# Graph attention layer with residual, second layer norm and neighbour max pooling

A Trainium2 kernel in raw Bass, and a series of changes to it. Each change is traced through the code, then its result is given.

For 4096 nodes in 32 tiles of 128, `edge_attention` normalises `x`, projects it into `wh_table`, takes a softmax over each node's neighbours, applies an ELU and adds the input; `edge_max` then takes a maximum over neighbours of the renormalised rows in `h1_table`. The edges go through ten batches. In round k of `range(NBT + 3)`, on the tensor engine of `range(NBT + 2)`, these engines run their stages for some of the batches k down to k - 3: the tensor engine aggregates, the scalar engine does exponentials and PSUM copies, the vector engine the edge arithmetic, and GpSimd the gathers and the power for the layer norm. Rows reach `h1_table` through the staging buffer `h1b`, one batch at a time. Counting semaphores order the engines and the DMAs; each DMA adds 16 when it has landed.

## The inputs

The reference program's inputs, by name, type and shape:

~~~text
x: float32 [4096, 128]
adj: int32 [4096, 4096]
L0_gnn_W: float32 [128, 128]
L0_gnn_a: float32 [1, 4, 64]
~~~

## The kernel

This version passes the check below. Parts that the changes do not touch are left out, as marked.

~~~python
from contextlib import ExitStack
import concourse.bass as bass
from concourse import mybir
F32 = mybir.dt.float32
I32 = mybir.dt.int32
I16 = mybir.dt.int16
BF16 = mybir.dt.bfloat16
F16 = mybir.dt.float16
ALU = mybir.AluOpType
ACT = mybir.ActivationFunctionType
AX = mybir.AxisListType.X
P = 128
ALPHA = 0.2
NEG_INF = -9000000000000000.0
EPS = 1e-05
class Chain:
    def __init__(self, eng, sem, base=0):
        self.eng, self.sem, self.base, self.n = eng, sem, base, 0
    def step(self, ins):
        self.n += 1
        ins.then_inc(self.sem, 1)
        self.eng.wait_ge(self.sem, self.base + self.n)
def general_path(nc, x, adj, W, a, out):
    N, D = x.shape
    H = a.shape[1]
    HD = a.shape[2] // 2
    T = N // P
    TG = 4
    NGRP = T // TG
    WX = D + 2 * H
    x_v = x.rearrange("(t p) d -> p t d", p=P)
    out_v = out.rearrange("(t p) d -> p t d", p=P)
    with ExitStack() as top:
        def sb(name, shape, dt=F32):
            return top.enter_context(nc.sbuf_tensor(name, shape, dt))
        ps = top.enter_context(nc.psum_tensor("ps", [P, 8, 512], F32))
# ... lines 37 to 57 left out
        def layernorm(tag, load_x):
            with ExitStack() as ctx:
                def sem(name):
                    return ctx.enter_context(nc.semaphore(f"{tag}_{name}"))
# ... lines 62 to 68 left out
                def _(sp):
                    if load_x:
                        sp.dma_start(wx[:, 0:D], W).then_inc(w_in, 16)
                        sp.dma_start(abc[:, :], a.rearrange("o h k -> o (h k)").broadcast_to([P, 2 * D])).then_inc(w_in, 16)
                        sp.dma_start(xs[:, :, :], x_v).then_inc(x_in, 16)
                @block.gpsimd
                def _(pool):
                    if load_x:
                        nc.gpsimd.memset(ident[:, :], 0.0).then_inc(id0, 1)
                        pool.wait_ge(id0, 1)
                        nc.gpsimd.affine_select(out=ident[:, :], in_=ident[:, :], compare_op=ALU.not_equal, fill=1.0,
                                                base=0, pattern=[[-1, P]], channel_multiplier=1).then_inc(id1, 1)
                G = 8
                NC_ = T // G
# ... lines 83 to 113 left out
                def _(act):
                    for c in range(NC_):
                        g = slice(c * G, c * G + G)
                        act.wait_ge(centred, c + 1)
                        nc.scalar.activation(u[:, c * G * D:(c + 1) * G * D], hn[:, g, :].rearrange("p t d -> p (t d)"),
                                             ACT.Square).then_inc(sq_done, 1)
                        act.wait_ge(var_ready, c + 1)
                        nc.scalar.activation(st[:, 3, g], st[:, 2, g], ACT.Sqrt).then_inc(std_ready, 1)
                    for g in range(NGRP):
                        act.wait_ge(tr_done, g + 1)
                        nc.scalar.copy(hT[:, g * 512:(g + 1) * 512], ps[:, g % 2, :]).then_inc(hT_ready, 1)
                        if load_x:
                            act.wait_ge(mm_done, g + 1)
                            nc.scalar.copy(whx[:, g * TG:g * TG + TG, :].rearrange("p (b k) w -> p b (k w)", b=2),
                                           ps[:, 2 + 2 * (g % 2):4 + 2 * (g % 2), 0:2 * WX]).then_inc(whx_ready, 1)
                    if load_x:
                        for h in range(H):
                            for c in range(N // 512):
                                act.wait_ge(mm_done, NGRP + h * (N // 512) + c + 1)
                                nc.scalar.copy(tb[:, h, c * 512:(c + 1) * 512], ps[:, 6 + c % 2, :]).then_inc(whx_ready, 1)
                @block.tensor
                def _(pe):
                    if load_x:
                        pe.wait_ge(id1, 1)
                        pe.wait_ge(wx_ready, 3)
                    for g in range(NGRP):
                        pe.wait_ge(h_ready, g * TG // G + 1)
                        if g >= 2:
                            pe.wait_ge(hT_ready, g - 1)
                        for k in range(TG):
                            last = nc.tensor.transpose(ps[:, g % 2, k * P:(k + 1) * P], hn[:, g * TG + k, :], ident[:, :])
                        last.then_inc(tr_done, 1)
                        if load_x:
                            pe.wait_ge(hT_ready, g + 1)
                            if g >= 2:
                                pe.wait_ge(whx_ready, g - 1)
                            for k in range(TG):
                                last = nc.tensor.matmul(ps[:, 2 + 2 * (g % 2) + k // 2, (k % 2) * WX:(k % 2 + 1) * WX],
                                                        hT[:, (g * TG + k) * P:(g * TG + k + 1) * P], wx[:, :], start=True, stop=True)
                            last.then_inc(mm_done, 1)
                    if load_x:
                        for h in range(H):
                            for c in range(N // 512):
                                n = h * (N // 512) + c
                                if n >= 2:
                                    pe.wait_ge(whx_ready, NGRP + n - 1)
                                nc.tensor.matmul(ps[:, 6 + c % 2, :], wab[:, h, :], hT[:, c * 512:(c + 1) * 512],
                                                 start=True, stop=True).then_inc(mm_done, 1)
        def dense_attention():
            with ExitStack() as ctx:
                def sem(name):
                    return ctx.enter_context(nc.semaphore(f"g0_{name}"))
# ... lines 166 to 169 left out
                C = T // 4
                STEPS = 2 + H * 6 + 4
                @block.sync
                def _(sp):
                    with sp.Fori(0, T) as t:
                        sp.wait_ge(tile_done, t + 1)
                        sp.dma_start(adjt[:, :], adj[bass.ds(t * P, P), :]).then_inc(adj_in, 16)
                @block.vector
                def _(dve):
                    nc.vector.memset(hp[:, :], 0.0).then_inc(tile_done, 1)
                    dve.wait_ge(tile_done, 1)
                    with dve.Fori(0, T) as t:
# ... lines 182 to 185 left out
                        for h in range(H):
# ... lines 187 to 190 left out
                            ch.step(nc.vector.tensor_tensor(u[:, :], u[:, :], negm[:, :], ALU.add))
                            nc.vector.tensor_reduce(nmax[:, h:h + 1], u[:, :], AX, ALU.max, negate=True).then_inc(e_ready, 1)
                            dve.wait_ge(p_ready, t * H + h + 1)
                            ch.step(nc.vector.reciprocal(rinv[:, h:h + 1], rsum[:, h:h + 1]))
                            dve.wait_ge(acc_done, t * H + h + 1)
                            ch.step(nc.vector.tensor_scalar(hp[:, h * HD:(h + 1) * HD], ps[:, 4, 0:HD], rinv[:, h:h + 1], None, ALU.mult))
                        xt = xs[:, bass.ds(t, 1), :].rearrange("p o d -> p (o d)")
                        nc.vector.tensor_scalar(u[:, 0:D], hp[:, :], 0.0, None, ALU.min).then_inc(elu_in, 1)
                        dve.wait_ge(elu_out, t + 1)
                        ch.step(nc.vector.scalar_tensor_tensor(out=u[:, 0:D], in0=hp[:, :], scalar=0.0, in1=u[:, D:2 * D], op0=ALU.max, op1=ALU.add))
                        ch.step(nc.vector.tensor_scalar(u[:, 0:D], u[:, 0:D], -1.0, None, ALU.add))
                        ch.step(nc.vector.tensor_scalar(hp[:, :], xt, 1.0, None, ALU.mult))
                        ch.step(nc.vector.tensor_tensor(hp[:, :], hp[:, :], u[:, 0:D], ALU.add))
                        nc.vector.tensor_scalar(xt, hp[:, :], 1.0, None, ALU.mult).then_inc(tile_done, 1)
                        dve.wait_ge(tile_done, t + 2)
                @block.scalar
                def _(act):
                    with act.Fori(0, T) as t:
                        for h in range(H):
                            act.wait_ge(e_ready, t * H + h + 1)
                            nc.scalar.activation(u[:, :], u[:, :], ACT.Exp, bias=nmax[:, h:h + 1],
                                                 accum_out=rsum[:, h:h + 1]).then_inc(p_ready, 1)
                            for c in range(C):
                                n = h * C + c
                                act.wait_ge(pT_done, t * (H * C) + n + 1)
                                nc.scalar.copy(pT[:, n % 2, :], ps[:, n % 2, :]).then_inc(pT_ready, 1)
                        act.wait_ge(elu_in, t + 1)
                        nc.scalar.activation(u[:, D:2 * D], u[:, 0:D], ACT.Exp).then_inc(elu_out, 1)
                @block.tensor
                def _(pe):
                    with pe.Fori(0, T) as t:
                        for h in range(H):
                            pe.wait_ge(p_ready, t * H + h + 1)
                            def transposes(c):
                                n = h * C + c
                                for k in range(4):
                                    last = nc.tensor.transpose(ps[:, n % 2, k * P:(k + 1) * P],
                                                               u[:, (c * 4 + k) * P:(c * 4 + k + 1) * P], ident[:, :])
                                last.then_inc(pT_done, 1)
                            transposes(0)
                            for c in range(C):
                                n = h * C + c
                                if c + 1 < C:
                                    if n:
                                        pe.wait_ge(pT_ready, t * (H * C) + n)
                                    transposes(c + 1)
                                pe.wait_ge(pT_ready, t * (H * C) + n + 1)
                                for k in range(4):
                                    j = c * 4 + k
                                    last = nc.tensor.matmul(ps[:, 4, 0:HD], pT[:, n % 2, k * P:(k + 1) * P],
                                                            whx[:, j, h * HD:(h + 1) * HD], start=(j == 0), stop=(j == T - 1))
                            last.then_inc(acc_done, 1)
        def dense_max():
            with ExitStack() as ctx:
                def sem(name):
                    return ctx.enter_context(nc.semaphore(f"g1_{name}"))
                NB = 4
# ... lines 248 to 252 left out
                def _(sp):
                    with sp.Fori(0, N // NB) as i:
                        for b in range(NB):
                            sp.wait_ge(copied, i * NB + NB)
                            sp.dma_start(tb[:, b, :].bitcast(I32), adj[bass.ds(i * NB + b, 1), :].broadcast_to([P, N])).then_inc(mask_in[b], 16)
                    sp.wait_ge(summed, T)
                    sp.dma_start(out_v, hn[:, :, :]).then_inc(out_done, 16)
                    sp.wait_ge(out_done, 16)
                @block.vector
                def _(dve):
                    nc.vector.memset(pooled[:, 0:NB], 0.0).then_inc(copied, NB)
                    dve.wait_ge(copied, NB)
                    with dve.Fori(0, N // NB) as i:
                        for b in range(NB):
                            dve.wait_ge(mask_in[b], i * 16 + 16)
                            nc.vector.memset(pooled[:, NB:NB + 1], 0.0)
                            nc.vector.tensor_tensor_reduce(out=u[:, :], in0=hT[:, :], in1=tb[:, b, :].bitcast(I32), scale=1.0, scalar=0.0,
                                                           op0=ALU.mult, op1=ALU.max, accum_out=pooled[:, b:b + 1]).then_inc(row_done, 1)
                            dve.wait_ge(row_done, i * NB + b + 1)
                        nc.vector.tensor_scalar(outT[:, bass.ds(i * NB, NB)], pooled[:, 0:NB], 1.0, None, ALU.mult).then_inc(copied, NB)
                        dve.wait_ge(copied, i * NB + 2 * NB)
                    for t in range(T):
                        dve.wait_ge(tr_done, t + 1)
                        nc.vector.tensor_tensor(hn[:, t, :], ps[:, t % 4, 0:D], xs[:, t, :], ALU.add).then_inc(summed, 1)
                @block.tensor
                def _(pe):
                    pe.wait_ge(copied, N + NB)
                    for t in range(T):
                        if t >= 4:
                            pe.wait_ge(summed, t - 3)
                        nc.tensor.transpose(ps[:, t % 4, 0:P], outT[:, t * P:(t + 1) * P], ident[:, :]).then_inc(tr_done, 1)
        layernorm("ln0", True)
        dense_attention()
        layernorm("ln1", False)
        dense_max()
ROW_GROUPS = [(0, 4, False), (4, 10, True), (10, 32, True)]
def tile_rows(table, t0, t1):
    pieces = []
    for a, b, strided in ROW_GROUPS:
        lo, hi = max(a, t0), min(b, t1)
        if lo < hi:
            rows = table[a * P:b * P, :].rearrange("(p g) d -> p g d" if strided else "(g p) d -> p g d", p=P)
            pieces.append((slice(lo, hi), rows[:, lo - a:hi - a, :]))
    return pieces
def edge_batches(tiles):
    blocks = {1: 11, 2: 8, 3: 7}
    def unit(t):
        b = blocks.get(t, 5 if t < 10 else 3)
        return (t, 0, 1, 24 if t < 4 else 16, 8 if t < 4 else 4 if t < 10 else 2, b)
    hubs = [(0, r, 8, 32, 4, 3) for r in range(8)]
    cuts = [1, 2, 4, 7, 10, 16, 22, 28, tiles]
    return [hubs[0:4], hubs[4:8]] + [[unit(t) for t in range(a, b)] for a, b in zip(cuts, cuts[1:])]
def flat(unit):
    return unit[2] == 1 and unit[3] == 8 * unit[4]
BITS = 8
BIG = 1e30
WORD = 2.0 ** -25
class Plan:
    def __init__(self, tiles):
        self.batches = edge_batches(tiles)
        self.units = [u for b in self.batches for u in b]
        self.n, self.nb = len(self.units), len(self.batches)
        self.unit0, self.size, self.at, self.block0, self.free_after = [], [], [], [], []
        self.off = []
# ... lines 317 to 352 left out
    def whole(self, k):
        return [] if k == 0 or not 0 <= k < self.nb else [0, 1] if k == 1 else [k]
    def tiles(self, k):
        return sorted({u[0] for j in self.whole(k) for u in self.batches[j]})
def edge_path(nc, x, adj, W, a, out, top, missed):
    N, D = x.shape
    H = a.shape[1]
    HD = a.shape[2] // 2
    T = N // P
    WX = D + 2 * H
    C = N // BITS
    plan = Plan(T)
    RING = plan.ring
    NV, NB, NBT = plan.n, plan.blocks, plan.nb
    MAXB = max(g[5] for g in plan.units)
    NA = 6
    NN = 2
    wh_table = nc.dram_tensor("wh_table", [N, WX], F32).ap()
    h1_table = nc.dram_tensor("h1_table", [N, D], F32).ap()
    def sb(name, shape, dt=F32):
        return top.enter_context(nc.sbuf_tensor(name, shape, dt))
    ps = top.enter_context(nc.psum_tensor("psf", [P, 8, 512], F32))
# ... lines 375 to 383 left out
    def edge_attention():
      with ExitStack() as ctx:
        def sbl(name, shape, dt=F32):
            return ctx.enter_context(nc.sbuf_tensor(name, shape, dt))
        def sem(name):
            return ctx.enter_context(nc.semaphore(name))
        U = max(len(b) for b in plan.batches)
        XW = max(len(b) * plan.wide(k) for k, b in enumerate(plan.batches))
        SK = max(sum(u[5] for u in b) * b[0][3] for b in plan.batches)
        UK = max(len(b) * b[0][3] for b in plan.batches)
        SIZE = max(plan.size)
        adjt = sbl("adjf", [P, NA, N // 2], I32)
        Rm = sbl("Rm", [P, RING, P], BF16)
        OQ = sbl("OQ", [P, RING, P])
        G = sbl("G", [P, RING, WX])
# ... lines 399 to 413 left out
        X = sbl("X", [P, 2, XW])
# ... lines 415 to 475 left out
        ag_ready = sem("ag_ready")
        hp_ready, ex_ready, var1_ready, rstd1_ready = sem("hp_ready"), sem("ex_ready"), sem("var1_ready"), sem("rstd1_ready")
        h1_ready, h1_stored = sem("h1_ready"), sem("h1_stored")
        block = ctx.enter_context(nc.Block("edges0"))
        oq_n = [0]
        for k in range(NBT):
            oq_n.append(oq_n[-1] + -(-plan.size[k] // 8))
        gat_need, tot = [], [0, 0]
        for k in range(NBT):
            tot[k % 2] += 16 * plan.size[k]
            gat_need.append(tot[k % 2])
        NWH = sum(len(tile_rows(wh_table, t, t + 4)) for t in range(0, T, 4))
        POINTS = 4
        POOL_LN = T // 8 - 1
        NCONST = 1 + BITS + 8 + 1
        TAKE = [3, 4, 4, 4, 4, 4, 4, 4]
        TAKE += [T - 1 - sum(TAKE)]
        def taken(k, j):
            if k < 0:
                return plan.last[0] + 1
            part = TAKE[k] * (j + 1) // POINTS if k < len(TAKE) and (k or j >= 2) else 0
            tiles = sum(TAKE[:k]) + part
            return plan.last[min(tiles, T - 1)] + 1
        def words_done(k, j):
            return max([t for t in range(T) if plan.last[t] < taken(k, j)], default=-1)
        def words_free(k, j):
            return min(words_done(k, j) + 2, T - 1)
        assert all(taken(k, POINTS - 2) >= plan.unit0[k + 1] + len(plan.batches[k + 1]) for k in range(NBT - 1))
        @block.sync
        def _(sp):
            sp.dma_start(wx[:, 0:D], W).then_inc(w_in, 16)
            sp.dma_start(abc[:, :], a.rearrange("o h k -> o (h k)").broadcast_to([P, 2 * D])).then_inc(w_in, 16)
            def load_adj(m):
                if m >= NA:
                    sp.wait_ge(packed, (m - NA) // 2 + 1)
                t, c = m // 2, (m % 2) * (N // 2)
                (_, rows), = tile_rows(adj, t, t + 1)
                sp.dma_start(adjt[:, m % NA, :], rows[:, 0, c:c + N // 2]).then_inc(adj_in[m % NA], 16)
            for c in range(4):
                for ts, rows in tile_rows(x, c * T // 4, (c + 1) * T // 4):
                    sp.dma_start(xs[:, ts, :], rows).then_inc(x_in[c], 16)
                if c in (1, 2):
                    load_adj(c - 1)
            for m in range(2, 2 * T):
                load_adj(m)
        @block.gpsimd
        def _(pool):
# ... lines 523 to 529 left out
            ch.step(nc.gpsimd.iota(cnum[:, :], pattern=[[1, C]], base=0, channel_multiplier=0,
                                   allow_small_or_imprecise_dtypes=True))
            nc.gpsimd.tensor_scalar(cnum[:, :], cnum[:, :], 2.0 ** -12, None, ALU.mult).then_inc(consts, 1)
            nc.gpsimd.memset(ones_b[:, :], 2.0 ** -13).then_inc(consts, 1)
            nc.gpsimd.iota(qpos[:, :], pattern=[[P, MAXB]], base=0, channel_multiplier=1,
                           allow_small_or_imprecise_dtypes=True).then_inc(consts, 1)
            nc.gpsimd.iota(iota[:, :], pattern=[[1, P]], base=1, channel_multiplier=0,
                           allow_small_or_imprecise_dtypes=True).then_inc(consts, 1)
            nc.gpsimd.iota(iota2[:, :], pattern=[[2, MAXB * P]], base=1, channel_multiplier=0,
                           allow_small_or_imprecise_dtypes=True).then_inc(consts, 1)
            nc.gpsimd.iota(slots[:, :], pattern=[[1, 32]], base=0, channel_multiplier=0,
                           allow_small_or_imprecise_dtypes=True).then_inc(consts, 1)
            nc.gpsimd.iota(rown[:, :], pattern=[[0, 1]], base=1, channel_multiplier=1,
                           allow_small_or_imprecise_dtypes=True).then_inc(consts, 1)
            nc.gpsimd.memset(avg[:, :], 1.0 / N).then_inc(consts, 1)
            ch.step(nc.gpsimd.memset(tri[:, :], 1.0))
# ... lines 546 to 555 left out
            for g in range(1, T // 4):
# ... lines 557 to 559 left out
                pool.wait_ge(summed, g)
            pool.wait_ge(wh_stored, 16 * NWH)
            for k in range(NBT + 3):
                tl = plan.tiles(k - 3)
                if tl:
                    pool.wait_ge(var1_ready, 2 * (k - 3))
                    g = slice(tl[0], tl[-1] + 1)
                    ch.step(nc.gpsimd.tensor_tensor(rstd[:, g], veps[:, g], half[:, g], ALU.pow))
                    nc.gpsimd.tensor_tensor(bias[:, g], bias[:, g], rstd[:, g], ALU.mult).then_inc(rstd1_ready, 1)
                if k < NBT:
                    pool.wait_ge(idx_ready, k + 1)
                    if plan.free_after[k] >= 0:
                        pool.wait_ge(agg_done, plan.tiles(plan.free_after[k])[-1] + 1)
                    for b in range(plan.size[k]):
                        n = plan.block0[k] + b
# ... lines 575 to 578 left out
        def _(act):
# ... lines 580 to 590 left out
            def store_wh(g):
                act.wait_ge(whx_ready, 4 * g + 4)
                for ts, rows in tile_rows(wh_table, 4 * g, 4 * g + 4):
                    act.dma_start(rows, whx[:, ts, :]).then_inc(wh_stored, 16)
            for g in range(T // 4 + 1):
                if g < T // 4:
# ... lines 597 to 607 left out
            def sum_words_to(last):
                nonlocal summed_to
                while summed_to < min(last, T - 1):
                    summed_to += 1
                    sum_words(summed_to)
# ... lines 613 to 620 left out
            def distances(k):
                for u in range(len(plan.batches[k])):
                    n, B = plan.unit0[k] + u, plan.batches[k][u][5]
                    act.wait_ge(mid_ready, k + 1)
                    if n >= NN:
                        act.wait_ge(r_ready, n - NN + 1)
                    nc.scalar.activation(near[:, n % NN, 0:B * P], iota2[:, 0:B * P], ACT.Abs, bias=mid[:, u:u + 1], scale=0.5).then_inc(near_ready, 1)
            def one_hots(k):
                for j in range(0, plan.size[k], 8):
# ... lines 630 to 641 left out
            def elus(k):
                tl = plan.tiles(k)
                if tl:
                    act.wait_ge(hp_ready, k)
                    nc.scalar.activation(ex[:, 0:len(tl), :], hp[:, 0:len(tl), :], ACT.Exp).then_inc(ex_ready, 1)
            def sums_out(k):
                for j, t in enumerate(plan.tiles(k)):
                    act.wait_ge(agg_done, t + 1)
                    if k - 1 >= 1:
                        act.wait_ge(hp_ready, k - 1)
                    nc.scalar.copy(ag[:, j, :], ps[:, 6 + t % 2, 0:D + H]).then_inc(ag_ready, 1)
            def h1_out(f):
                tl = plan.tiles(f)
                if tl:
                    act.wait_ge(rstd1_ready, f)
                    if f >= 2:
                        act.wait_ge(h1_stored, 16 * (f - 1))
                    for j, t in enumerate(tl):
                        nc.scalar.activation(h1b[:, j, :], xs[:, t, :], ACT.Relu, bias=bias[:, t:t + 1],
                                             scale=rstd[:, t:t + 1]).then_inc(h1_ready, 1)
                    act.wait_ge(h1_ready, tl[-1] + 1)
                    (_, rows), = tile_rows(h1_table, tl[0], tl[-1] + 1)
                    act.dma_start(rows, h1b[:, 0:len(tl), :]).then_inc(h1_stored, 16)
            sum_words_to(words_done(-1, POINTS - 1))
            for k in range(NBT + 3):
                elus(k - 3)
                diagonals(k - 2)
                if k < NBT:
                    distances(k)
                sum_words_to(words_done(k, 0))
                exponentials(k - 2)
                if k < NBT:
                    one_hots(k)
                sum_words_to(words_done(k, 1))
                if k == 1:
                    act.wait_ge(wh_stored, 16 * NWH)
                    act.wait_ge(mean_done, 1)
                    nc.scalar.copy(mwh[:, 0:D], ps[:, 7, 0:D]).then_inc(mean_ready, 1)
                sums_out(k - 2)
                sum_words_to(words_done(k, 2))
                h1_out(k - 3)
                sum_words_to(words_done(k, 3))
            act.wait_ge(h1_stored, 16 * (NBT - 1))
        @block.tensor
        def _(pe):
            def pack(t):
                if t >= 2:
                    pe.wait_ge(words_summed, t - 1)
                o = ps[:, t % 2, :]
                for k in range(BITS):
                    m = 2 * t + k // 4
                    if k % 4 == 0:
                        pe.wait_ge(adj_in[m % NA], 16 * (m // NA + 1))
                    bits = adjt[:, m % NA, (k % 4) * C:(k % 4 + 1) * C].bitcast(F16).rearrange("p (c h) -> p c h", h=2)[:, :, 0]
                    nc.tensor.matmul(o, packw[:, k, :], bits, start=(k == 0), stop=False)
                nc.tensor.matmul(o, ones_b[:, :], cnum[:, :], start=False, stop=True).then_inc(packed, 1)
            def means():
                pe.wait_ge(summed, T // 4 - 1)
                for k in range(4):
                    last = nc.tensor.matmul(ps[:, 7, 0:D], avg[:, :], whsum[:, k, :], start=(k == 0), stop=(k == 3))
                last.then_inc(mean_done, 1)
# ... lines 703 to 729 left out
            packs = 0
            def pack_to(last):
                nonlocal packs
                while packs < last:
                    packs += 1
                    pack(packs)
            def offsets(k):
# ... lines 737 to 740 left out
                Xk = X[:, k % 2, 0:nu * plan.wide(k)].rearrange("p (u w) -> p u w", u=nu)
                nc.tensor.matmul(ps[:, 2, 512 - nu:512], tri[:, :], Xk[:, :, K + 1], start=True, stop=True).then_inc(off_done, 1)
            def max_back(k):
                if plan.whole(k):
# ... lines 745 to 754 left out
            def select(k):
                W_ = plan.wide(k)
# ... lines 757 to 767 left out
            def turn(k):
                for j in range(0, plan.size[k], 8):
# ... lines 770 to 774 left out
                                                   Rm[:, plan.at[k] + b, :], identb[:, :])
                    last.then_inc(oqt_done, 1)
            def scores_by_row(j):
                Kj = plan.batches[j][0][3]
                pe.wait_ge(e2_ready, j + 1)
                pe.wait_ge(oq_ready, oq_n[j + 1])
                for u, unit in enumerate(plan.batches[j]):
                    for b in range(unit[5]):
                        o = plan.off[j][u] + b
                        last = nc.tensor.matmul(ps[:, 4, u * Kj * H:(u + 1) * Kj * H], OQ[:, plan.at[j] + o, :],
                                                E2[:, o * Kj * H:(o + 1) * Kj * H], start=(b == 0), stop=(b == unit[5] - 1))
                last.then_inc(rowe_done, 1)
            def aggregate(k):
                tl = plan.tiles(k)
                for t in tl:
                    pe.wait_ge(g_ready, t + 1)
                    if t >= 2:
                        pe.wait_ge(ag_ready, t - 1)
                    blocks = [plan.at[j] + plan.off[j][u] + b for j in plan.whole(k)
                              for u, unit in enumerate(plan.batches[j]) if unit[0] == t for b in range(unit[5])]
                    for n, b in enumerate(blocks):
                        nc.tensor.matmul(ps[:, 6 + t % 2, 0:D + H], OQ[:, b, :], G[:, b, 0:D + H], start=(n == 0), stop=False)
                    if t == 0:
                        pe.wait_ge(mean_ready, 2)
                    pe.wait_ge(dnone_ready, t + 1)
                    nc.tensor.matmul(ps[:, 6 + t % 2, 0:D + H], dnone[:, t - tl[0], :], mwh[:, :], start=False, stop=True).then_inc(agg_done, 1)
            for k in range(NBT + 2):
                if k < NBT:
                    offsets(k)
                max_back(k - 2)
                if k < NBT:
                    select(k)
                    turn(k)
                if k == 0:
                    means()
                pack_to(words_free(k, 0))
                pack_to(words_free(k, 1))
                aggregate(k - 2)
                pack_to(words_free(k, 2))
                if 0 <= k - 1 < NBT:
                    scores_by_row(k - 1)
                pack_to(words_free(k, 3))
        @block.vector
        def _(dve):
            ch = Chain(dve, chain)
            step = ch.step
            V = nc.vector
            def mark(ins):
                ch.n += 1
                ins.then_inc(chain, 1)
                return ch.n
            def need(n):
                dve.wait_ge(chain, n)
            def apart(ins):
                n = mark(ins)
                yield
                need(n)
            def together(*stages):
                stages = list(stages)
                while stages:
                    stages = [st for st in stages if next(st, True) is None]
# ... lines 836 to 838 left out
            for k in range(BITS):
                V.tensor_scalar(packw[:, k, :], ident[:, :], float(1 << (8 + k)), None, ALU.mult).then_inc(packw_ready, 1)
            V.tensor_copy(identb[:, :], ident[:, :]).then_inc(packw_ready, 1)
            dve.wait_ge(w_in, 32)
# ... lines 843 to 849 left out
            for c in range(4):
                dve.wait_ge(x_in[c], 16 * len(tile_rows(x, c * T // 4, (c + 1) * T // 4)))
                ts = range(c * T // 4, (c + 1) * T // 4)
                for t in ts:
# ... lines 854 to 858 left out
                g = slice(ts[0], ts[-1] + 1)
                V.tensor_scalar(veps[:, g], agg[:, g, 1], EPS, None, ALU.add).then_inc(var0_ready, 1)
                for t in ts[POOL_LN:]:
                    last = V.tensor_scalar(hn[:, t, :], xs[:, t, :], agg[:, t, 0:1], 0.0, ALU.subtract, ALU.max)
# ... lines 863 to 933 left out
            def rows_of_edges(k):
# ... lines 935 to 954 left out
                if plan.free_after[k] >= 0:
                    dve.wait_ge(agg_done, plan.tiles(plan.free_after[k])[-1] + 1)
                yield
                need(n)
# ... lines 959 to 961 left out
                for u in range(nu):
                    B = batch[u][5]
# ... lines 964 to 1010 left out
            def scores(k):
                K, S = plan.batches[k][0][3], plan.size[k]
# ... lines 1013 to 1018 left out
                V.tensor_tensor(E2[:, 0:S * K * H].rearrange("p (b k h) -> p b k h", b=S, k=K), eqk, ek, ALU.mult
                                ).then_inc(e2_ready, 1)
            def maxima(k):
                tl = plan.tiles(k)
                if tl:
                    g = slice(tl[0], tl[-1] + 1)
                    dve.wait_ge(words_summed, tl[-1] + 1)
                    V.tensor_scalar(none[:, g], sums[:, g], C * (C - 1) / 2 * WORD, None, ALU.is_le).then_inc(none_ready, 1)
                batch = plan.batches[k]
                nu, K = len(batch), batch[0][3]
                vk = valid[:, k % 3, 0:nu * K]
                yield from apart(V.tensor_scalar(vk, vk, -1.0, BIG, ALU.add, ALU.mult))
                dve.wait_ge(rowe_done, k + 1)
                emk = em[:, 0:nu * K, :]
                yield from apart(V.tensor_tensor(emk, ps[:, 4, 0:nu * K * H].rearrange("p (k h) -> p k h", h=H), spread(vk, nu * K, H), ALU.add))
# ... lines 1034 to 1045 left out
            def less_max(k):
                dve.wait_ge(mback_done, k)
                n0 = 0
                for j in plan.whole(k):
                    S = plan.size[j]
# ... lines 1051 to 1053 left out
                    yield from apart(V.tensor_tensor(dq[:, at, :], e[:, at, :], dq[:, at, :], ALU.subtract))
                    V.tensor_scalar(dq[:, at, :], dq[:, at, :], 0.0, None, ALU.min).then_inc(d_ready, 1)
                    n0 += S
            def weigh(k):
                for j in plan.whole(k):
                    dve.wait_ge(p_ready, j + 1)
                    for u, unit in enumerate(plan.batches[j]):
# ... lines 1061 to 1067 left out
                        yield
            def finish(k):
                tl = plan.tiles(k)
                nt = len(tl)
                g = slice(tl[0], tl[-1] + 1)
                dve.wait_ge(ag_ready, tl[-1] + 1)
                yield from apart(V.reciprocal(den[:, 0:nt, :], ag[:, 0:nt, D:D + H]))
                V.tensor_tensor(hp[:, 0:nt, :].rearrange("p t (h d) -> p t h d", h=H),
                                ag[:, 0:nt, 0:D].rearrange("p t (h d) -> p t h d", h=H),
                                den[:, 0:nt, :].rearrange("p t (h o) -> p t h o", o=1).broadcast_to([P, nt, H, HD]),
                                ALU.mult).then_inc(hp_ready, 1)
                dve.wait_ge(hp_ready, k)
                yield from apart(V.scalar_tensor_tensor(out=xs[:, g, :].rearrange("p t d -> p (t d)"), in0=hp[:, 0:nt, :].rearrange("p t d -> p (t d)"), scalar=0.0,
                                                        in1=xs[:, g, :].rearrange("p t d -> p (t d)"), op0=ALU.max, op1=ALU.add))
            def finish_rest(k):
                tl = plan.tiles(k)
                nt = len(tl)
                g = slice(tl[0], tl[-1] + 1)
                dve.wait_ge(ex_ready, k)
                line = lambda ap: ap.rearrange("p t d -> p (t d)")
                yield from apart(V.tensor_scalar(line(ex[:, 0:nt, :]), line(ex[:, 0:nt, :]), 1.0, -1.0, ALU.min, ALU.add))
                yield from apart(V.tensor_tensor(line(xs[:, g, :]), line(ex[:, 0:nt, :]), line(xs[:, g, :]), ALU.add))
                for t in tl:
                    n = mark(V.bn_stats(stats[:, t % 8, :], xs[:, t, :]))
                yield
                need(n)
                for t in tl:
                    n = mark(V.bn_aggr(agg[:, t, :], stats[:, t % 8, :]))
                yield
                need(n)
                V.tensor_scalar(veps[:, g], agg[:, g, 1], EPS, None, ALU.add).then_inc(var1_ready, 1)
                V.tensor_scalar(bias[:, g], agg[:, g, 0], -1.0, None, ALU.mult).then_inc(var1_ready, 1)
            def split_scores():
                dve.wait_ge(whx_ready, T)
                s_all = whx[:, :, D + H:D + 2 * H]
                E3 = E2[:, 0:T * H].rearrange("p (t h) -> p t h", h=H)
                step(V.tensor_copy(s3[:, 0, :, :], s_all))
                step(V.tensor_tensor(E3, s_all, s3[:, 0, :, :], ALU.subtract))
                step(V.tensor_copy(s3[:, 1, :, :], E3))
                V.tensor_tensor(s3[:, 2, :, :], E3, s3[:, 1, :, :], ALU.subtract).then_inc(s_copied, 1)
                dve.wait_ge(s_copied, 1)
            def when(there, stage, k):
                return [stage(k)] if there else []
            take_words(-1, POINTS - 1)
            for k in range(NBT + 3):
                new = k < NBT
                together(*when(new, extract, k))
                together(*when(plan.tiles(k - 3), finish, k - 3))
                together(*when(0 <= k - 2 < NBT, maxima, k - 2))
                take_words(k, 0)
                if k == 0:
                    split_scores()
                together(*when(new, rows_of_edges, k), *when(plan.whole(k - 2), less_max, k - 2))
                together(*when(plan.tiles(k - 3), finish_rest, k - 3))
                take_words(k, 1)
                together(*when(plan.whole(k - 2), weigh, k - 2))
                together(*when(new, edges, k))
                take_words(k, 2)
                together(*when(0 <= k - 1 < NBT, scores, k - 1))
                take_words(k, 3)
            dve.wait_ge(words_summed, T)
# ... lines 1129 to 1141 left out
    def edge_max():
      with ExitStack() as ctx:
        def sbl(name, shape, dt=F32):
            return ctx.enter_context(nc.sbuf_tensor(name, shape, dt))
        def sem(name):
            return ctx.enter_context(nc.semaphore(name))
        NG = 12
# ... lines 1149 to 1154 left out
        S = sbl("S", [P, 5, P])
        Sb = sbl("Sb", [P, 4, P])
        OL = sbl("OL", [P, 6, P])
# ... lines 1158 to 1165 left out
        LASTB = {plan.unit_block0[i] + plan.units[i][5] - 1: i for i in range(NV)}
        FIRSTB = {plan.unit_block0[i]: i for i in range(NV)}
        @block.gpsimd
        def _(pool):
            for n in range(NB):
                if n >= NG:
                    pool.wait_ge(tr_done, n - NG + 1)
                pool.indirect_dma_start(G1[:, n % NG, :], None, h1_table,
                                        bass.IndirectOffsetOnAxis(ap=idx[:, n:n + 1], axis=0)).then_inc(found[n % NG], 16)
        @block.scalar
        def _(act):
            for n in range(NB + 4):
                if n < NB:
                    if n >= 3:
                        act.wait_ge(fps_done, n - 2)
                    nc.scalar.activation(dg[:, n % 3, :], identb[:, :], ACT.Copy, scale=keep[:, n:n + 1]).then_inc(diag_ready, 1)
                if 0 <= n - 1 < NB:
                    m = n - 1
                    act.wait_ge(fps_done, m + 1)
                    if m >= 3:
                        act.wait_ge(scan_done, m - 2)
                    nc.scalar.copy(Fl[:, m % 3, :], ps[:, 7 * (m % 2), 0:P]).then_inc(fl_ready, 1)
                if 0 <= n - 4 < NB:
                    m = n - 4
                    act.wait_ge(back_done, m + 1)
                    if m >= 4:
                        act.wait_ge(pool_done, m - 3)
                    nc.scalar.copy(Sb[:, m % 4, :], ps[:, 3 + m % 2, 0:P]).then_inc(sb_ready, 1)
        @block.tensor
        def _(pe):
            pe.wait_ge(ones_ready, 2)
            nc.tensor.matmul(ps[:, 6, 0:3], onesf[:, :], missed[:, 0:3], start=True, stop=True).then_inc(miss_done, 1)
            for n in range(NB + 5):
                if n < NB:
# ... lines 1200 to 1216 left out
                if 0 <= n - 5 < NB:
# ... lines 1218 to 1221 left out
                    if m in FIRSTB and i >= 2:
                        pe.wait_ge(pool_used, i - 1)
                    nc.tensor.matmul(ps[:, 5 + i % 2, 0:P], OL[:, m % 6, :], Sb[:, m % 4, :],
                                     start=(m in FIRSTB), stop=(m in LASTB)).then_inc(pool_done, 1)
        @block.vector
        def _(dve):
            V = nc.vector
# ... lines 1229 to 1237 left out
            for n in range(NB + 7):
# ... lines 1239 to 1253 left out
                if m in LASTB:
                    i = LASTB[m]
                    t, r, F, K, GR, B = plan.units[i]
                    dve.wait_ge(pool_done, m + 1)
                    o = ps[:, 5 + i % 2, 0:P]
                    if F > 1:
                        if r == 0:
                            last = V.tensor_copy(pl[:, 0, :], o)
                        else:
                            last = V.tensor_tensor(pl[:, 0, :], pl[:, 0, :], o, ALU.max)
                        last.then_inc(pool_used, 1)
                        dve.wait_ge(pool_used, i + 1)
                        if r == F - 1:
                            V.tensor_tensor(rows_out[:, t, :], pl[:, 0, :], xs[:, t, :], ALU.add).then_inc(out_ready, 1)
                    else:
                        V.tensor_tensor(rows_out[:, t, :], o, xs[:, t, :], ALU.add).then_inc(pool_used, 1)
        @block.sync
        def _(sp):
            for t in range(T):
                sp.wait_ge(pool_used, plan.last[t] + 1)
                if t == 0:
                    sp.wait_ge(out_ready, 1)
                (_, rows), = tile_rows(out, t, t + 1)
                sp.dma_start(rows[:, 0, :], rows_out[:, t, :]).then_inc(stored, 16)
            sp.wait_ge(stored, 16 * T)
    edge_attention()
    edge_max()
def gnn_kernel(nc, x, adj, W, a, out):
    with ExitStack() as kept:
        missed = kept.enter_context(nc.sbuf_tensor("missed", [P, 4], F32))
# ... lines 1284 to 1288 left out
_INS = ['x', 'adj', 'L0_gnn_W', 'L0_gnn_a']
_OUTS = [((4096, 128), 'float32')]
def kernel(**inputs):
# ... lines 1292 to 1297 left out
    for name in _INS:
        a = _np.ascontiguousarray(inputs[name])
        arrays[f"in_{name}_dram"] = a
        args.append(nc.dram_tensor(f"in_{name}_dram", a.shape, _mybir.dt.from_np(a.dtype), kind="ExternalInput").ap())
    for i, (shape, dtype) in enumerate(_OUTS):
        dt = _mybir.dt.from_np(_np.dtype(dtype))
        args.append(nc.dram_tensor(f"out_{i}_dram", shape, dt, kind="ExternalOutput").ap())
# ... lines 1305 to 1309 left out
~~~

## The check

Each version is built for the chip and then run in the instruction-level simulator with its race detector on. The run must end, and the outputs must be finite and agree with the reference within bounds. A version can fail by a data race (a PSUM bank conflict among them), a semaphore race, a deadlock, NaN or inf, wrong values, a read of memory that it has not written, or a refusal by the build. The simulator fills memory that was never written with NaN and refuses most reads of bytes that still belong to an earlier tile.

## Change 1, to the kernel above

This one passes the check and is taken as given; a later change starts from it.

~~~diff
--- before.py
+++ after.py
@@ -485,6 +485,9 @@
             tot[k % 2] += 16 * plan.size[k]
             gat_need.append(tot[k % 2])
         NWH = sum(len(tile_rows(wh_table, t, t + 4)) for t in range(0, T, 4))
+        h1_parts = [0]
+        for k in range(1, NBT):
+            h1_parts.append(h1_parts[-1] + len(tile_rows(h1_table, plan.tiles(k)[0], plan.tiles(k)[-1] + 1)))
         POINTS = 4
         POOL_LN = T // 8 - 1
         NCONST = 1 + BITS + 8 + 1
@@ -660,8 +663,8 @@
                         nc.scalar.activation(h1b[:, j, :], xs[:, t, :], ACT.Relu, bias=bias[:, t:t + 1],
                                              scale=rstd[:, t:t + 1]).then_inc(h1_ready, 1)
                     act.wait_ge(h1_ready, tl[-1] + 1)
-                    (_, rows), = tile_rows(h1_table, tl[0], tl[-1] + 1)
-                    act.dma_start(rows, h1b[:, 0:len(tl), :]).then_inc(h1_stored, 16)
+                    for ts, rows in tile_rows(h1_table, tl[0], tl[-1] + 1):
+                        act.dma_start(rows, h1b[:, ts.start - tl[0]:ts.stop - tl[0], :]).then_inc(h1_stored, 16)
             sum_words_to(words_done(-1, POINTS - 1))
             for k in range(NBT + 3):
                 elus(k - 3)
~~~

## Change 2, on top of change 1

~~~diff
--- before.py
+++ after.py
@@ -285,13 +285,13 @@
         dense_attention()
         layernorm("ln1", False)
         dense_max()
-ROW_GROUPS = [(0, 4, False), (4, 10, True), (10, 32, True)]
+ROW_GROUPS = [(0, 1), (1, 2), (2, 3), (3, 4), (4, 10), (10, 32)]
 def tile_rows(table, t0, t1):
     pieces = []
-    for a, b, strided in ROW_GROUPS:
+    for a, b in ROW_GROUPS:
         lo, hi = max(a, t0), min(b, t1)
         if lo < hi:
-            rows = table[a * P:b * P, :].rearrange("(p g) d -> p g d" if strided else "(g p) d -> p g d", p=P)
+            rows = table[a * P:b * P, :].rearrange("(p g) d -> p g d", g=b - a)
             pieces.append((slice(lo, hi), rows[:, lo - a:hi - a, :]))
     return pieces
 def edge_batches(tiles):
@@ -658,7 +658,7 @@
                 if tl:
                     act.wait_ge(rstd1_ready, f)
                     if f >= 2:
-                        act.wait_ge(h1_stored, 16 * (f - 1))
+                        act.wait_ge(h1_stored, 16 * h1_parts[f - 1])
                     for j, t in enumerate(tl):
                         nc.scalar.activation(h1b[:, j, :], xs[:, t, :], ACT.Relu, bias=bias[:, t:t + 1],
                                              scale=rstd[:, t:t + 1]).then_inc(h1_ready, 1)
@@ -684,7 +684,7 @@
                 sum_words_to(words_done(k, 2))
                 h1_out(k - 3)
                 sum_words_to(words_done(k, 3))
-            act.wait_ge(h1_stored, 16 * (NBT - 1))
+            act.wait_ge(h1_stored, 16 * h1_parts[NBT - 1])
         @block.tensor
         def _(pe):
             def pack(t):
~~~

The change gives each of the first four tiles its own row group, uses one rearrange for every group, and counts `h1_stored` through `h1_parts`. Two things are to be checked: whether `tile_rows` maps every tile and partition to the table row that the rest of the kernel assumes, and whether every wait on `x_in`, `wh_stored` and `h1_stored` matches the number of pieces issued.

For a one-tile group `g=b - a` is 1, so `"(p g) d -> p g d"` puts row a * 128 + p on partition p. The former `"(g p) d -> p g d"` over tiles 0 to 3 put row g * 128 + p there, which is the same row. For (4, 10) the group has 768 rows and g is 6; for (10, 32) it has 2816 rows and g is 22. Both leave p at 128, as `p=P` did. Every tile keeps its table rows, and calls for a single tile still get one piece to unpack.

`x` now arrives in 5, 2, 1 and 1 pieces, and the vector engine waits for `16 * len(tile_rows(...))` from the same calls. `NWH` is summed over the calls that `store_wh` makes: 4 + 1 + 2 + 5 = 12. In `h1_out` only batch 3, tiles 2 and 3, has two pieces, taken from `h1b` at 0:1 and 1:2. `h1_parts` is [0, 1, 2, 4, 5, 6, 7, 8, 9, 10]. Batch 4 thus waits for 64, both pieces included, and the closing wait is 160, the sum of all ten stores.

Verdict: it passes the check.

Result: the version passed the check.

## Change 3, to the kernel above

~~~diff
--- before.py
+++ after.py
@@ -1085,8 +1085,8 @@
                 g = slice(tl[0], tl[-1] + 1)
                 dve.wait_ge(ex_ready, k)
                 line = lambda ap: ap.rearrange("p t d -> p (t d)")
-                yield from apart(V.tensor_scalar(line(ex[:, 0:nt, :]), line(ex[:, 0:nt, :]), 1.0, -1.0, ALU.min, ALU.add))
-                yield from apart(V.tensor_tensor(line(xs[:, g, :]), line(ex[:, 0:nt, :]), line(xs[:, g, :]), ALU.add))
+                yield from apart(V.scalar_tensor_tensor(out=line(xs[:, g, :]), in0=line(ex[:, 0:nt, :]), scalar=1.0,
+                                                        in1=line(xs[:, g, :]), op0=ALU.min, op1=ALU.add))
                 for t in tl:
                     n = mark(V.bn_stats(stats[:, t % 8, :], xs[:, t, :]))
                 yield
@@ -1264,9 +1264,11 @@
                         last.then_inc(pool_used, 1)
                         dve.wait_ge(pool_used, i + 1)
                         if r == F - 1:
-                            V.tensor_tensor(rows_out[:, t, :], pl[:, 0, :], xs[:, t, :], ALU.add).then_inc(out_ready, 1)
+                            V.scalar_tensor_tensor(out=rows_out[:, t, :], in0=pl[:, 0, :], scalar=-1.0, in1=xs[:, t, :],
+                                                   op0=ALU.add, op1=ALU.add).then_inc(out_ready, 1)
                     else:
-                        V.tensor_tensor(rows_out[:, t, :], o, xs[:, t, :], ALU.add).then_inc(pool_used, 1)
+                        V.scalar_tensor_tensor(out=rows_out[:, t, :], in0=o, scalar=-1.0, in1=xs[:, t, :],
+                                               op0=ALU.add, op1=ALU.add).then_inc(pool_used, 1)
         @block.sync
         def _(sp):
             for t in range(T):
~~~

The change leaves out the ELU's minus one when `finish_rest` updates `xs`, and adds it where `edge_max` forms `rows_out`. Two things are to be checked: whether the second layer norm, from `bn_stats` to the `Relu` in `h1_out`, is unaffected by a constant added to `xs`, and whether every `rows_out` tile receives the minus one exactly once.

`finish` leaves max(hp, 0) + x in `xs`, and the new instruction adds min(ex, 1.0), so each element of a row is larger by one than before. Up to rounding, `bn_stats` and `bn_aggr` then give a mean larger by one and the same variance. `bias` is the negated mean, multiplied on GpSimd by `rstd`, and `h1_out` forms Relu(rstd * xs + bias): the added one and the shift of the mean cancel. The update reads and writes the same pattern of `xs` in place, and `apart` marks it on `chain` and waits before `bn_stats` starts, so one mark in place of two is counted correctly.

In `edge_max` tile 0 has eight units with F = 8, and `rows_out` is formed only under `r == F - 1`, hence once. Tiles 1 to 31 have one unit each with F = 1 and take the `else` branch once. Both instructions compute (maximum - 1) + `xs`, so all 32 tiles get the term exactly once. The `else` branch has a single PSUM input, `o`, and both keep their former increments.

Verdict: it passes the check.

Result: the version passed the check.

## Change 4, to the kernel above

This one passes the check and is taken as given; a later change starts from it.

~~~diff
--- before.py
+++ after.py
@@ -654,14 +654,19 @@
                 tl = plan.tiles(f)
                 if tl:
                     act.wait_ge(rstd1_ready, f)
-                    if f >= 2:
-                        act.wait_ge(h1_stored, 16 * (f - 1))
+                    if f == NBT - 1:
+                        act.wait_ge(rowe_done, NBT)
+                        rows_h = E2[:, 0:len(tl) * D].rearrange("p (t d) -> p t d", d=D)
+                    else:
+                        rows_h = h1b[:, 0:len(tl), :]
+                        if f >= 2:
+                            act.wait_ge(h1_stored, 16 * (f - 1))
                     for j, t in enumerate(tl):
-                        nc.scalar.activation(h1b[:, j, :], xs[:, t, :], ACT.Relu, bias=bias[:, t:t + 1],
+                        nc.scalar.activation(rows_h[:, j, :], xs[:, t, :], ACT.Relu, bias=bias[:, t:t + 1],
                                              scale=rstd[:, t:t + 1]).then_inc(h1_ready, 1)
                     act.wait_ge(h1_ready, tl[-1] + 1)
                     (_, rows), = tile_rows(h1_table, tl[0], tl[-1] + 1)
-                    act.dma_start(rows, h1b[:, 0:len(tl), :]).then_inc(h1_stored, 16)
+                    act.dma_start(rows, rows_h).then_inc(h1_stored, 16)
             sum_words_to(words_done(-1, POINTS - 1))
             for k in range(NBT + 3):
                 elus(k - 3)
@@ -679,8 +684,11 @@
                     nc.scalar.copy(mwh[:, 0:D], ps[:, 7, 0:D]).then_inc(mean_ready, 1)
                 sums_out(k - 2)
                 sum_words_to(words_done(k, 2))
-                h1_out(k - 3)
+                if k <= NBT:
+                    h1_out(k - 3)
                 sum_words_to(words_done(k, 3))
+            h1_out(NBT - 2)
+            h1_out(NBT - 1)
             act.wait_ge(h1_stored, 16 * (NBT - 1))
         @block.tensor
         def _(pe):
@@ -784,9 +792,9 @@
                         last = nc.tensor.matmul(ps[:, 4, u * Kj * H:(u + 1) * Kj * H], OQ[:, plan.at[j] + o, :],
                                                 E2[:, o * Kj * H:(o + 1) * Kj * H], start=(b == 0), stop=(b == unit[5] - 1))
                 last.then_inc(rowe_done, 1)
-            def aggregate(k):
+            def aggregate(k, part=slice(None)):
                 tl = plan.tiles(k)
-                for t in tl:
+                for t in tl[part]:
                     pe.wait_ge(g_ready, t + 1)
                     if t >= 2:
                         pe.wait_ge(ag_ready, t - 1)
@@ -1112,6 +1120,13 @@
             for k in range(NBT + 3):
                 new = k < NBT
                 together(*when(new, extract, k))
+                if k > NBT:
+                    together(*when(k - 2 < NBT, maxima, k - 2))
+                    together(finish(k - 3))
+                    together(*when(k - 2 < NBT, less_max, k - 2))
+                    together(*when(k - 2 < NBT, weigh, k - 2))
+                    together(finish_rest(k - 3))
+                    continue
                 together(*when(plan.tiles(k - 3), finish, k - 3))
                 together(*when(0 <= k - 2 < NBT, maxima, k - 2))
                 take_words(k, 0)
~~~

## Change 5, to the kernel above

~~~diff
--- before.py
+++ after.py
@@ -674,7 +674,7 @@
                     one_hots(k)
                 sum_words_to(words_done(k, 1))
                 if k == 1:
-                    act.wait_ge(wh_stored, 16 * NWH)
+                    act.wait_ge(wh_stored, 16 * (T // 4))
                     act.wait_ge(mean_done, 1)
                     nc.scalar.copy(mwh[:, 0:D], ps[:, 7, 0:D]).then_inc(mean_ready, 1)
                 sums_out(k - 2)
~~~

The change lowers the scalar engine's wait on `wh_stored` before the copy into `mwh` from `16 * NWH` to `16 * (T // 4)`. Two things are to be checked: whether `16 * (T // 4)` is a count of `wh_stored` that identifies which stores have landed, and whether no instruction ordered by this wait needs a store beyond that count to have finished.

`T // 4` is 8, so the wait asks for 128. `store_wh` issues one DMA per piece of `tile_rows(wh_table, 4 * g, 4 * g + 4)`, each adding 16. For g = 2 the tiles 8 to 11 cross the border of `ROW_GROUPS` at 10 and give two pieces; the other seven calls give one each. `NWH` is therefore 9 and the full sum is 144.

A level of 128 is reached when any eight of the nine have landed. The Trainium skill's page "DMA: Bandwidth & Descriptors" states that completion is not FIFO per issuing engine. The first eight stores can meet the wait with the ninth open, and so can a set with the ninth landed and an earlier one open. The value does not name its stores, which is a semaphore race on `wh_stored`.

The copy into `mwh` reads `ps[:, 7, 0:D]`, which `mean_done` orders, and the gathers stand behind `pool.wait_ge(wh_stored, 16 * NWH)`. Neither of these printed readers relies on the lowered wait for the store that it can leave open; the ambiguous count itself breaks the check.

Verdict: it fails with a semaphore race.

Result: the version failed with a semaphore race.

~~~text
SemaphoreRace: Activation (I-872) waits for semaphore $126 wh_stored >= 128, which can be met by Activation (I-764) (incremented it to 16), Activation (I-775) (incremented it to 32), Activation (I-785) (incremented it to 48), Activation (I-786) (incremented it to 64), Activation (I-797) (incremented it to 80), Activation (I-807) (incremented it to 96), Activation (I-818) (incremented it to 112), Activation (I-825) (incremented it to 128) and also by Activation (I-775) (incremented it to 32), Activation (I-785) (incremented it to 48), Activation (I-786) (incremented it to 64), Activation (I-797) (incremented it to 80), Activation (I-807) (incremented it to 96), Activation (I-818) (incremented it to 112), Activation (I-825) (incremented it to 128), Activation (I-827) (incremented it to 144): on hardware the wait may pass after either.
~~~

## Change 6, on top of change 2

~~~diff
--- before.py
+++ after.py
@@ -684,7 +684,7 @@
                 sum_words_to(words_done(k, 2))
                 h1_out(k - 3)
                 sum_words_to(words_done(k, 3))
-            act.wait_ge(h1_stored, 16 * h1_parts[NBT - 1])
+            act.wait_ge(h1_stored, 16 * (NBT - 1))
         @block.tensor
         def _(pe):
             def pack(t):
~~~

The change sets the scalar engine's closing wait on `h1_stored` to `16 * (NBT - 1)` in place of `16 * h1_parts[NBT - 1]`. Two things are to be checked: whether `16 * (NBT - 1)` equals the total that all stores issued by `h1_out` add to `h1_stored`, and whether every row of `h1_table` has landed before the gathers of `edge_max` read it.

In the version it starts from, `h1_out` stores batches 1 to 9, and batch 3 covers tiles 2 and 3, which now lie in two row groups. The stores number 1 + 1 + 2 + 1 + 1 + 1 + 1 + 1 + 1 = 10, which brings `h1_stored` to 160. `16 * (NBT - 1)` is 144, one store short.

Which store is left open follows from the wait ahead of batch 9. It is `16 * h1_parts[f - 1]` with `h1_parts[8]` = 9, again 144, so the first nine stores have landed before batch 9 writes `h1b`. The tenth store, tiles 28 to 31, is issued after that. The closing wait is already met at that moment and passes with this store in flight.

`edge_max` then gathers rows of `h1_table` with `pool.indirect_dma_start`, on another queue. The Trainium skill's page "DMA: Bandwidth & Descriptors" gives the completion semaphore as the ordering between DMAs, and the level waited for does not include the tenth store. The gather can read rows of tiles 28 to 31 before they are written: a data race on `h1_table`.

Verdict: it fails with a data race.

Result: the version failed with a data race.

~~~text
RaceCondition: Single-core race (core 0)
READ(h1_table) without proper synchronization with prior op WRITE(h1_table) that updates h1_stored to 160, but this READ only waited on h1_stored >= 144. Both are SDMA packets (numbered per (queue, engine) ring, over the whole run, in the order their producers registered them): prior is packets on HWDGE queue of Activation (qActDynamicHW) engines 0,1,2,3,4,5,6,7,8,9,10,11,12,13,14,15 (#21 on engine 0); current is packet #146 on SWDGE queue 0 (qPoolDynamic) engine 0: different DMA queues, and nothing but a waited semaphore orders packets across queues. Remedy: wait the earlier DMA's semaphore b [cut]
[cut]
~~~

## Change 7, on top of change 4

This one passes the check and is taken as given; later changes start from it.

~~~diff
--- before.py
+++ after.py
@@ -684,11 +684,8 @@
                     nc.scalar.copy(mwh[:, 0:D], ps[:, 7, 0:D]).then_inc(mean_ready, 1)
                 sums_out(k - 2)
                 sum_words_to(words_done(k, 2))
-                if k <= NBT:
-                    h1_out(k - 3)
+                h1_out(k - 3)
                 sum_words_to(words_done(k, 3))
-            h1_out(NBT - 2)
-            h1_out(NBT - 1)
             act.wait_ge(h1_stored, 16 * (NBT - 1))
         @block.tensor
         def _(pe):
@@ -817,10 +814,14 @@
                     means()
                 pack_to(words_free(k, 0))
                 pack_to(words_free(k, 1))
-                aggregate(k - 2)
-                pack_to(words_free(k, 2))
-                if 0 <= k - 1 < NBT:
+                if k == NBT:
+                    aggregate(k - 2, slice(0, 3))
                     scores_by_row(k - 1)
+                    aggregate(k - 2, slice(3, None))
+                else:
+                    aggregate(k - 2)
+                    if 0 <= k - 1 < NBT:
+                        scores_by_row(k - 1)
                 pack_to(words_free(k, 3))
         @block.vector
         def _(dve):
~~~

## Change 8, on top of change 7

~~~diff
--- before.py
+++ after.py
@@ -666,7 +666,7 @@
                                              scale=rstd[:, t:t + 1]).then_inc(h1_ready, 1)
                     act.wait_ge(h1_ready, tl[-1] + 1)
                     (_, rows), = tile_rows(h1_table, tl[0], tl[-1] + 1)
-                    act.dma_start(rows, rows_h).then_inc(h1_stored, 16)
+                    act.dma_start(rows, h1b[:, 0:len(tl), :]).then_inc(h1_stored, 16)
             sum_words_to(words_done(-1, POINTS - 1))
             for k in range(NBT + 3):
                 elus(k - 3)
@@ -684,8 +684,11 @@
                     nc.scalar.copy(mwh[:, 0:D], ps[:, 7, 0:D]).then_inc(mean_ready, 1)
                 sums_out(k - 2)
                 sum_words_to(words_done(k, 2))
-                h1_out(k - 3)
+                if k <= NBT:
+                    h1_out(k - 3)
                 sum_words_to(words_done(k, 3))
+            h1_out(NBT - 2)
+            h1_out(NBT - 1)
             act.wait_ge(h1_stored, 16 * (NBT - 1))
         @block.tensor
         def _(pe):
~~~

The change makes the store in `h1_out` read `h1b` for every batch, and moves the last two `h1_out` calls behind the scalar loop. Two things are to be checked: whether `h1b` holds the rows just computed at each store, including the one for `f == NBT - 1`, and whether nothing inside the loops waits for a result of the two moved calls.

`NBT` is 10, so for f = 9 `rows_h` is a view of `E2`, and the four activations for tiles 28 to 31 write `rows_h[:, j, :]` there. `act.wait_ge(h1_ready, tl[-1] + 1)` waits until these writes are done. The store after it reads `h1b[:, 0:len(tl), :]`, the first four slots of `h1b`. Those were last written by `h1_out(8)` for j = 0 to 3, which are tiles 22 to 25.

The rows of `h1_table` for tiles 28 to 31 thus receive the rows of tiles 22 to 25, and the results in `E2` are not what this store sends. `h1_out(8)` waited for `h1_ready` 28 before its own store, and both stores only read `h1b`, so no access is unordered and every value is finite. For f = 1 to 8 `rows_h` and the store name the same slots.

The moved calls raise `h1_ready` and `h1_stored`, whose printed waits stand in `h1_out` itself and at the closing line, so they do not block the loops. `edge_max` gathers from `h1_table`, and every node with a neighbour in tiles 28 to 31 takes another node's row into its maximum in that neighbour's place.

Verdict: it gives wrong values.

Result: the version gave wrong values.

~~~text
output 0 (4096, 128): relative error 1.515e-01 (under 2e-2 is asked for); farthest at (967, 38): -1.2570476531982422 for 2.4896888732910156
~~~
